# A change to a kernel

A Trainium2 kernel in raw Bass. Each change is traced through the code before it is run; then its result is given, and at the end why.

## The inputs

The reference program's inputs, by name, type and shape:

~~~text
x: float32 [8, 256, 256]
ctx_768: float32 [8, 120, 192]
L0_xattn_W_proj: float32 [192, 256]
L0_xattn_b_proj: float32 [256]
L0_xattn_g_state: float32 [256]
L0_xattn_beta_state: float32 [256]
L0_xattn_g_input: float32 [256]
L0_xattn_beta_input: float32 [256]
L0_xattn_g_out: float32 [256]
L0_xattn_beta_out: float32 [256]
L0_xattn_W_u: float32 [512, 256]
L0_xattn_b_u: float32 [256]
L0_xattn_W_r: float32 [512, 256]
L0_xattn_b_r: float32 [256]
L0_xattn_W_n: float32 [512, 256]
L0_xattn_b_n: float32 [256]
L1_xattn_ln1_g: float32 [256]
L1_xattn_ln1_b: float32 [256]
L1_xattn_a1_Wq: float32 [256, 1024]
L1_xattn_a1_Wk: float32 [256, 1024]
L1_xattn_a1_Wv: float32 [256, 1024]
L1_xattn_a1_Wo: float32 [1024, 256]
L1_xattn_a1_bo: float32 [256]
L1_xattn_ln2_g: float32 [256]
L1_xattn_ln2_b: float32 [256]
L1_xattn_a2_Wq: float32 [256, 1024]
L1_xattn_a2_Wk: float32 [192, 1024]
L1_xattn_a2_Wv: float32 [192, 1024]
L1_xattn_a2_Wo: float32 [1024, 256]
L1_xattn_a2_bo: float32 [256]
L1_xattn_ln3_g: float32 [256]
L1_xattn_ln3_b: float32 [256]
L1_xattn_ff_Wp: float32 [256, 2048]
L1_xattn_ff_bp: float32 [2048]
L1_xattn_ff_Wo: float32 [1024, 256]
L1_xattn_ff_bo: float32 [256]
~~~

## The kernel

This version passes the check below. Parts that the changes do not touch are left out, as marked.

~~~python
from collections import namedtuple
from contextlib import ExitStack
import concourse.bass as bass
from concourse import mybir
F32 = mybir.dt.float32
F32R = mybir.dt.float32r
ALU = mybir.AluOpType
ACT = mybir.ActivationFunctionType
AX = mybir.AxisListType
B, S, D = 8, 256, 256
SC, DC = 120, 192
HEADS, DH = 16, 64
PAIRS = HEADS // 2
FF = 1024
KT = D // 128
NT = S // 128
EPS = 1e-5
L0B = 2
# ... lines 19 to 24 stand in the diff
         "L1_xattn_ln1_g", "L1_xattn_ln1_b", "L1_xattn_ln2_g", "L1_xattn_ln2_b",
         "L1_xattn_ln3_g", "L1_xattn_ln3_b"]
NPC = KT * len(PCOLS) + 2 * FF // 128
ROWS = ["L0_xattn_b_proj", "L0_xattn_g_out", "L0_xattn_beta_out", "L1_xattn_a1_bo", "L1_xattn_a2_bo", "L1_xattn_ff_bo"]
WSETS = [["L0_xattn_W_proj", "L0_xattn_W_r", "L0_xattn_W_u", "L0_xattn_W_n"],
# ... lines 30 to 32 left out
KTILES = {"L0_xattn_W_proj": 2, "L0_xattn_W_r": 4, "L0_xattn_W_u": 4, "L0_xattn_W_n": 4,
# ... lines 34 to 36 left out
NCOL = {w: D if w.startswith("L0") or w.endswith("Wo") else 2 * FF if w.endswith("Wp") else HEADS * DH for w in KTILES}
WIDTH = {w: KTILES[w] * NCOL[w] for w in KTILES}
WCHUNKS = [-(-sum(WIDTH[w] for w in ws) // CH) for ws in WSETS]
HALF = CH // 2
AT = {"L0_xattn_W_proj": 0, "L0_xattn_W_r": 512, "L0_xattn_W_u": 1536, "L0_xattn_W_n": 2560,
# ... lines 42 to 57 stand in the diff
       columns(A2W + "q", 1), columns(A2W + "v", 1), whole(2, 6, 2048), whole(2, 7, 3072)] \
    + [whole(3, c, 4096 + c * CH) for c in range(4)] + [whole(3, 4, 0), whole(3, 5, 1024)]
Phase = namedtuple("Phase", "n cols gamma beta bias wo")
A1 = Phase(1, S, "L1_xattn_ln1_g", "L1_xattn_ln1_b", "L1_xattn_a1_bo", "L1_xattn_a1_Wo")
A2 = Phase(2, SC, "L1_xattn_ln2_g", "L1_xattn_ln2_b", "L1_xattn_a2_bo", "L1_xattn_a2_Wo")
FFN = Phase(3, 0, "L1_xattn_ln3_g", "L1_xattn_ln3_b", "L1_xattn_ff_bo", "L1_xattn_ff_Wo")
STEPS = 2 * B * PAIRS
# ... lines 65 to 80 left out
def build(nc, x, ctx_p, weights, params, rows, ident_in, x1_dram, x2_dram, x3_dram, out):
    es = ExitStack()
    with es:
        def sb(name, shape, dt=F32, where=es):
            return where.enter_context(nc.sbuf_tensor(name, shape, dt))
        def sem(name):
# ... lines 87 to 93 stand in the diff
        neg_half = sb("neg_half", [128, L0T])
        ve = sb("var_eps", [128, L0T])
        ve2 = sb("var_eps2", [128, L0T])
        negm = sb("neg_mean", [128, L0T])
# ... lines 98 to 116 left out
        with ExitStack() as l0:
            rb0 = sb("l0_rows_bc", [128, 3, D], where=l0)
            negmx = sb("l0_neg_mean_x", [128, L0T], where=l0)
            nmrx = sb("l0_neg_mean_rstd_x", [128, L0T], where=l0)
            x0 = sb("l0_x", [128, 2, L0T, D], where=l0)
            c0 = sb("l0_ctx", [SC, 2, L0B, D], where=l0)
            xTf = sb("l0_xT", [128, 2, KT, L0T * 128], where=l0)
# ... lines 124 to 130 stand in the diff
            tkh = sb("l0_tok_hi", [SC, L0B, D], F32R, where=l0)
            tkl = sb("l0_tok_lo", [SC, L0B, D], F32R, where=l0)
            nm0 = sb("l0_negmax", [128, L0T], where=l0)
            nms0 = sb("l0_negmax_scaled", [128, L0T], where=l0)
            sum0 = sb("l0_sum", [128, L0T], where=l0)
            e2 = sb("l0_eps_sum2", [128, L0T], where=l0)
            p0 = sb("l0_p", [128, L0T, SC], where=l0)
            pTh0 = sb("l0_pT_hi", [SC, L0T * 128], F32R, where=l0)
            pTl0 = sb("l0_pT_lo", [SC, L0T * 128], F32R, where=l0)
            rt = sb("l0_rhat", [128, L0T, D], where=l0)
            xh0 = sb("l0_xhat", [128, L0T, D], where=l0)
            psf = sb("l0_psT", [128, KT, L0T * 128], where=l0)
            psh = sb("l0_psT_hi", [128, KT, L0T * 128], F32R, where=l0)
            psl = sb("l0_psT_lo", [128, KT, L0T * 128], F32R, where=l0)
            inf = sb("l0_inT", [128, KT, L0T * 128], where=l0)
            inh = sb("l0_inT_hi", [128, KT, L0T * 128], F32R, where=l0)
            inl = sb("l0_inT_lo", [128, KT, L0T * 128], F32R, where=l0)
            tr = sb("l0_tanh_r", [128, KT, L0T * 128], where=l0)
            rph = sb("l0_rps_hi", [128, KT, L0T * 128], F32R, where=l0)
            rpl = sb("l0_rps_lo", [128, KT, L0T * 128], F32R, where=l0)
            tu = sb("l0_tanh_u", [128, KT, L0T * 128], where=l0)
            keep = sb("l0_keep", [128, KT, L0T * 128], where=l0)
            cand = sb("l0_cand", [128, KT, L0T * 128], where=l0)
            x1o = sb("l0_out", [128, L0T, D], where=l0)
        with ExitStack() as l1:
            xin = sb("x_in", [128, NT, D], where=l1)
            xhat = sb("xhat", [128, NT, D], where=l1)
            hf = xhat
            xb = sb("x_plus_bias", [128, 2, NT, D], where=l1)
            hh = sb("hT_hi", [128, 2, KT, S], F32R, where=l1)
            hl = sb("hT_lo", [128, 2, KT, S], F32R, where=l1)
            xo = sb("x_out", [128, NT, D], where=l1)
            with ExitStack() as att:
                qkh = sb("qkT_hi", [128, PAIRS, 2, S], F32R, where=att)
                qkl = sb("qkT_lo", [128, PAIRS, 2, S], F32R, where=att)
                vv = sb("v_hi_lo", [128, NT, HEADS * VW], F32R, where=att)
                p = sb("p", [128, 2, 2, NT * S], where=att)
                pTh = sb("pT_hi", [128, 2, 2, NT * S], F32R, where=att)
                pTl = sb("pT_lo", [128, 2, 2, NT * S], F32R, where=att)
                negmax = sb("negmax", [128, 2, NT, 2], where=att)
                expsum = sb("expsum", [128, 2, NT, 2], where=att)
                rs = sb("rsum", [128, 2, NT * 2], where=att)
                rT = sb("rsumT", [128, 2, S], where=att)
                ob = sb("oT_low_values", [128, S], where=att)
                of = sb("oT", [128, 2, S], where=att)
                on = sb("oT_scaled", [128, S], where=att)
                oh = sb("oT_hi", [128, PAIRS, S], F32R, where=att)
# ... lines 178 to 184 stand in the diff
            fu = p[:, 0, 1, :].rearrange("p (a n) -> p a n", a=2)
            fh = qkh[:, :, 0, :]
            fl = qkl[:, :, 0, :]
        bank = [es.enter_context(nc.psum_tensor(f"bank{i}", [128, 512], F32)) for i in range(8)]
# ... lines 189 to 193 left out
        staged = [sem(f"weights_staged{i}") for i in range(STAGES)]
        w_hi_ready = sem("w_hi_ready")
        w_ready = sem("w_ready")
        z = {n: sem("l0_" + n) for n in (
            "x_in0", "x_in1", "c_in0", "c_in1", "rows_in", "xT", "cT", "xT_full", "xT_hi", "xT_split", "cT_hi", "cT_split", "stats",
            "rstd", "xhat", "tokT", "tok", "tokT_hi", "tokT_split", "tok_full", "tok_hi", "tok_split", "scores",
            "negmax", "exp", "pT", "pT_hi", "pT_split", "routed", "rstats", "rrstd", "rhat", "psT", "ps_full",
            "ps_hi", "ps_split", "inT", "in_full", "in_hi", "in_split", "gate_r", "tanh_r", "rps", "rps_hi",
            "rps_split", "gate_u", "tanh_u", "kept", "gate_n", "cand", "new_step", "new", "new_tok", "ostats", "orstd",
            "ohat", "scaled", "out", "stored")}
        y = {n: sem("l1_" + n) for n in (
            "in", "xb", "stats", "rstd", "xhat", "hT", "h_full", "h_hi", "h_split", "out", "stored", "c_in", "cT",
            "cT_hi", "cT_lo", "qk", "qk_hi", "qk_lo", "v", "v_hi", "v_lo", "scores", "negmax", "exp", "rsum",
            "rsum_row", "rT", "pT", "pT_hi", "pT_lo", "o", "o_low", "o_sum", "o_norm", "o_hi", "o_lo", "wo", "up", "gelu", "glu",
            "f_hi", "f_lo", "down")}
        NI = B // L0B
        sums_dram = nc.dram_tensor("rsums_dram", (2, 2, S), F32, kind="Internal").ap()
        def wcols(name, kt, lo_col, n):
            a = AT[name] + kt * NCOL[name] + lo_col
            return WH[:, a:a + n], WL[:, a:a + n]
        def load_weights(sp, first, last):
# ... lines 215 to 237 stand in the diff
            else:
                nc.vector.tensor_tensor(dst, src, hi, ALU.subtract).then_inc(w_ready, 1)
        def v_bank(b, c):
            return bank[7 if b < B or c == 0 else 3]
        def v_rows(b):
            return 128 if b < B else SC
        def v_src(b, c):
            return v_bank(b, c)[0:v_rows(b), :].rearrange("p (g e d) -> p g e d", g=4, e=2)
        def v_dst(b, c, low):
            part = vv[0:v_rows(b), c // 2, c % 2 * 4 * 2 * VW:(c % 2 + 1) * 4 * 2 * VW]
            part = part.rearrange("p (g s d) -> p g s d", g=4, s=4)
            return part[:, :, 1:3, :] if low else part[:, :, 0:4:3, :]
        def first_c():
            return bank[4][:, :].rearrange("p (k n) -> p k n", k=KT)[:, :, 0:L0B * SC]
        def first_tokT():
            return bank[4][:, :].rearrange("p (k n) -> p k n", k=KT)[:, :, 0:L0B * SC]
        def c_src():
            return bank[7][:, :].rearrange("p (k n) -> p k n", k=KT)[:, :, 0:SC]
        def k_bank(b, c):
            return bank[3 if c == 1 or b == B else 7]
        def k_src(b, c, e):
            return k_bank(b, c)[e * DH:(e + 1) * DH, 0:4 * SC].rearrange("p (g n) -> p g n", g=4)
# ... lines 260 to 267 left out
        def score_bank(G, e):
            return bank[(2 * G + e) % 3 if G < STEPS // 2 else G % 3]
        def scores_at(G, e, t):
            if G < STEPS // 2:
                return score_bank(G, e)[:, t * S:(t + 1) * S]
            return score_bank(G, e)[:, t * S + e * SC:t * S + (e + 1) * SC]
        def cols_of(G):
            return S if G < STEPS // 2 else SC
# ... lines 276 to 279 left out
        def _(sp):
            for a in (z, y):
                sp.sem_inc(a["stored"], 16)
            def batches(dram, first, n):
                return dram[bass.ds(first, n), :, :].rearrange("b (t p) d -> p (b t) d", p=128)
            def load_x(it):
                if it >= 2:
                    sp.wait_ge(z["xT"], it - 1)
                    sp.wait_ge(z["xhat"], it - 1)
                sp.dma_start(x0[:, it % 2, :, :], batches(x, it * L0B, L0B)).then_inc(z[f"x_in{it % 2}"], 16)
            def load_c(it):
# ... lines 291 to 297 stand in the diff
            load_c(0)
            sp.dma_start(ident[:, :], ident_in).then_inc(consts_in, 16)
            load_x(0)
            sp.dma_start(pp[:, :], params).then_inc(consts_in, 16)
            load_weights(sp, 0, 1)
            for i in range(len(ROWS)):
                sp.dma_start(row(ROWS[i]), rows[i:i + 1, :].partition_broadcast(128)).then_inc(z["rows_in"], 16)
            load_weights(sp, 1, STAGES)
            load_x(1)
            load_c(1)
            load_weights(sp, STAGES, 12 - STAGES)
# ... lines 309 to 312 left out
            load_weights(sp, 12 - STAGES, 12)
            for it in range(NI):
                store_first(it)
            sp.wait_ge(z["stored"], 16 * (NI + 1))
            source = (x1_dram, x2_dram, x3_dram)
            result = (x2_dram, x3_dram, out)
            def load(b):
                if b >= 1:
                    sp.wait_ge(y["xb"], b)
                    sp.wait_ge(y["xhat"], b * NT)
                if b >= B:
                    sp.wait_ge(y["stored"], 16 * (b - B + 2))
                sp.dma_start(xin[:, :, :], batches(source[b // B], b % B, 1)).then_inc(y["in"], 16)
# ... lines 326 to 342 stand in the diff
                for e in range(2):
                    sp.dma_start(rT[e * DH:(e + 1) * DH, G % 2, :], sums_dram[G % 2, e:e + 1, :].partition_broadcast(DH)
                                 ).then_inc(y["rT"], 16)
            load(0)
            load_context(B)
# ... lines 348 to 354 stand in the diff
                    load(b + 2)
                if i == 5 and B < b + 2 < 2 * B:
                    load_context(b + 2)
                if b == 1 and i < 4:
                    load_weights(sp, 12 + i, 13 + i)
                if b == B - 1 and i >= 2 and i < 6:
                    load_weights(sp, 14 + i, 15 + i)
                if b == B + 1 and i < 4:
# ... lines 363 to 368 stand in the diff
                    load(b + 2)
                store(b)
            sp.wait_ge(y["stored"], 16 * (3 * B + 1))
        @block.gpsimd
        def _(pool):
            nc.gpsimd.memset(neg_half[:, :], -0.5).then_inc(neg_half_ready, 1)
            pool.wait_ge(neg_half_ready, 1)
            def scale_and_shift(inv, var, shift, nm, stats, done, it):
                pool.wait_ge(stats, it + 1)
                nc.gpsimd.tensor_tensor(inv[:, :], var[:, :], neg_half[:, :], ALU.pow).then_inc(done, 1)
                pool.wait_ge(done, 2 * it + 1)
                nc.gpsimd.tensor_tensor(shift[:, :], nm[:, :], inv[:, :], ALU.mult).then_inc(done, 1)
# ... lines 381 to 388 left out
            def gain_out(it):
# ... lines 390 to 392 left out
                nc.gpsimd.tensor_tensor(x1o[:, :, :], x1o[:, :, :],
                                        row("L0_xattn_g_out").unsqueeze(1).broadcast_to([128, L0T, D]),
                                        ALU.mult).then_inc(z["scaled"], 1)
                pool.wait_ge(z["scaled"], it + 1)
                nc.gpsimd.tensor_tensor(x1o[:, :, :], x1o[:, :, :],
                                        row("L0_xattn_beta_out").unsqueeze(1).broadcast_to([128, L0T, D]),
# ... lines 399 to 434 left out
            def split_o(G):
                pool.wait_ge(y["o_sum"], G + 1)
                pool.wait_ge(y["rT"], 32 * (G + 1))
                if G >= 1:
                    pool.wait_ge(y["o_lo"], G)
                nc.gpsimd.tensor_tensor(on[:, :].rearrange("p (t q) -> p t q", t=NT),
                                        of[:, G % 2, :].rearrange("p (t q) -> p t q", t=NT),
                                        rT[:, G % 2, :].rearrange("p (q t) -> p t q", t=NT),
                                        ALU.mult).then_inc(y["o_norm"], 1)
                pool.wait_ge(y["o_norm"], G + 1)
                nc.gpsimd.tensor_tensor(oh[:, G % PAIRS, :], on[:, :], ones[:, :], ALU.mult).then_inc(y["o_hi"], 1)
                pool.wait_ge(y["o_hi"], G + 1)
                nc.gpsimd.tensor_tensor(ol[:, G % PAIRS, :], on[:, :], oh[:, G % PAIRS, :].bitcast(F32),
                                        ALU.subtract).then_inc(y["o_lo"], 1)
# ... lines 449 to 467 left out
        def _(act):
# ... lines 469 to 478 left out
            def hi_context(it):
                act.wait_ge(z["cT"], it + 1)
                nc.scalar.copy(cTh[:, :, :], first_c()).then_inc(z["cT_hi"], 1)
# ... lines 482 to 496 left out
            def hi_pT(it):
                act.wait_ge(z["pT"], it + 1)
                nc.scalar.copy(pTh0[:, :], bank[2][0:SC, :]).then_inc(z["pT_hi"], 1)
# ... lines 500 to 596 left out
            def round_context(b):
                act.wait_ge(y["cT"], b - B + 1)
                nc.scalar.copy(ch[:, :, :], c_src()).then_inc(y["cT_hi"], 1)
# ... lines 600 to 609 left out
            def round_pT(G):
                r, n = (128, NT * S) if cols_of(G) == S else (SC, S)
                for e in range(2):
                    act.wait_ge(y["pT"], 2 * G + e + 1)
                    nc.scalar.copy(pTh[0:r, G % 2, e, 0:n], bank[4 + e][0:r, 0:n]).then_inc(y["pT_hi"], 1)
            def copy_low_values(G):
                act.wait_ge(y["o"], G + 1)
                if G >= 1:
                    act.wait_ge(y["o_sum"], G)
                nc.scalar.copy(ob[0:DH, :], bank[6][DH:128, 0:S])
                nc.scalar.copy(ob[DH:128, :], bank[6][0:DH, S:2 * S]).then_inc(y["o_low"], 1)
# ... lines 621 to 668 left out
            def step_cross(G):
# ... lines 670 to 690 left out
                if b == B and i in (3, 4):
                    act.wait_ge(y["wo"], B)
# ... lines 693 to 696 left out
            def feed_forward(b):
                it = b - 2 * B
                for j in range(FF // 128):
                    act.wait_ge(y["up"], it * 8 + j + 1)
                    if 8 * it + j >= 2:
                        act.wait_ge(y["glu"], it * 8 + j - 1)
                    nc.scalar.activation(gl[:, j % 2, :], bank[j % 4][:, S:2 * S], ACT.Gelu,
                                         bias=pp[:, NPC - 8 + j:NPC - 7 + j]).then_inc(y["gelu"], 1)
# ... lines 705 to 712 left out
            def round_f(it, j):
                act.wait_ge(y["glu"], it * 8 + j + 1)
# ... lines 715 to 727 left out
            for G in range(STEPS // 2):
                step_self(G)
            for G in range(STEPS // 2, STEPS):
# ... lines 731 to 734 left out
        def _(dve):
            dve.wait_ge(consts_in, 16 * 2)
            def statistics(src, dst, n, sm, base):
                for t in range(n):
                    nc.vector.bn_stats(st6[:, t, :], src(t)).then_inc(sm, 1)
                dve.wait_ge(sm, base + n)
                apart(dve)
                for t in range(n):
                    nc.vector.bn_aggr(dst[:, t, :], st6[:, t, :]).then_inc(sm, 1)
                dve.wait_ge(sm, base + 2 * n)
                for t in range(n):
                    nc.vector.tensor_scalar(dst[:, t, 1:2], dst[:, t, 1:2], EPS, None, ALU.add).then_inc(sm, 1)
            def normalise(dst, src, stat, inv, n, done):
                for t in range(n):
                    nc.vector.tensor_scalar(dst(t), src(t), stat[:, t, 0:1], inv[:, t:t + 1],
                                            ALU.subtract, ALU.mult).then_inc(done, 1)
            steps = 0
            def moments(src, dst):
                nonlocal steps
                for t in range(L0T):
                    last = nc.vector.bn_stats(st6[:, t, :], src(t))
# ... lines 756 to 758 left out
                for t in range(L0T):
                    last = nc.vector.bn_aggr(dst[:, t, :], st6[:, t, :])
# ... lines 761 to 770 left out
            def lo_xT(it):
                for kt in range(KT):
                    dve.wait_ge(z["xT_hi"], KT * it + kt + 1)
                    last = nc.vector.tensor_tensor(xTl[:, kt, :], bank[(5, 0)[kt]][:, :], xTh[:, kt, :].bitcast(F32),
                                                   ALU.subtract)
# ... lines 776 to 783 stand in the diff
                    last = nc.vector.scalar_tensor_tensor(out=tTl[:, m, :], in0=first_tokT()[:, m, :],
                                                          scalar=pcol("L0_xattn_b_proj", m),
                                                          in1=tTh[:, m, :].bitcast(F32), op0=ALU.add, op1=ALU.subtract)
                last.then_inc(z["tokT_split"], 1)
            def full_tokens(it):
# ... lines 789 to 791 left out
                nc.vector.tensor_tensor(tkf[:, :, :], bank[4][0:SC, :].rearrange("p (b n) -> p b n", b=L0B),
                                        row("L0_xattn_b_proj")[0:SC].unsqueeze(1).broadcast_to([SC, L0B, D]),
                                        ALU.add).then_inc(z["tok_full"], 1)
            def lo_tokens(it):
                dve.wait_ge(z["tok_hi"], it + 1)
                nc.vector.tensor_tensor(tkl[:, :, :], tkf[:, :, :], tkh[:, :, :].bitcast(F32),
                                        ALU.subtract).then_inc(z["tok_split"], 1)
            def max_first(it):
# ... lines 800 to 803 left out
                nc.vector.tensor_scalar(nms0[:, :], nm0[:, :], D ** -0.5, None, ALU.mult).then_inc(z["negmax"], 1)
            def lo_pT(it):
                dve.wait_ge(z["pT_hi"], it + 1)
                nc.vector.tensor_tensor(pTl0[:, :], bank[2][0:SC, :], pTh0[:, :].bitcast(F32),
                                        ALU.subtract).then_inc(z["pT_split"], 1)
            def lo_state(it):
                for kt in range(KT):
                    dve.wait_ge(z["ps_hi"], KT * it + kt + 1)
                    last = nc.vector.tensor_tensor(psl[:, kt, :], psf[:, kt, :], psh[:, kt, :].bitcast(F32),
                                                   ALU.subtract)
                last.then_inc(z["ps_split"], 1)
            def lo_routed(it):
                for kt in range(KT):
                    dve.wait_ge(z["in_hi"], KT * it + kt + 1)
                    last = nc.vector.tensor_tensor(inl[:, kt, :], inf[:, kt, :], inh[:, kt, :].bitcast(F32),
                                                   ALU.subtract)
                last.then_inc(z["in_split"], 1)
            def routed_stats(it):
# ... lines 822 to 828 left out
                moments(lambda t: bank[(1, 3)[t // 2]][:, t % 2 * D:(t % 2 + 1) * D], mv2)
                nc.vector.tensor_scalar(negm2[:, :], mv2[:, :, 0], -1.0, None, ALU.mult)
                nc.vector.tensor_tensor(ve2[:, :], mv2[:, :, 1], e2[:, :], ALU.add).then_inc(z["rstats"], 1)
            def out_stats(it):
# ... lines 833 to 835 left out
                moments(lambda t: bank[(1, 3)[t // 2]][:, t % 2 * D:(t % 2 + 1) * D], mv)
                nc.vector.tensor_scalar(negm[:, :], mv[:, :, 0], -1.0, None, ALU.mult)
                nc.vector.tensor_scalar(ve[:, :], mv[:, :, 1], 4.0 * EPS, None, ALU.add).then_inc(z["ostats"], 1)
            def first_layer(it):
# ... lines 840 to 855 left out
                for m in range(KT):
                    dve.wait_ge(z["rps_hi"], it * KT + m + 1)
                    nc.vector.scalar_tensor_tensor(out=rpl[:, m, :], in0=tr[:, m, :], scalar=0.5,
                                                   in1=rph[:, m, :].bitcast(F32), op0=ALU.mult,
                                                   op1=ALU.subtract).then_inc(z["rps_split"], 1)
# ... lines 861 to 879 left out
                for m in range(KT):
# ... lines 881 to 885 left out
                    nc.vector.tensor_tensor(cand[:, m, :], cand[:, m, :], keep[:, m, :], ALU.subtract
# ... lines 887 to 917 left out
            def prepare_lo(b):
                dve.wait_ge(y["h_hi"], b + 1)
                nc.vector.tensor_tensor(hl[:, b % 2, :, :], hf[:, :, :], hh[:, b % 2, :, :].bitcast(F32),
# ... lines 921 to 928 stand in the diff
                    for e in range(2):
                        nc.vector.tensor_reduce(negmax[:, G % 2, :, e],
                                                score_bank(G, e)[:, :].rearrange("p (t n) -> p t n", t=NT),
# ... lines 932 to 935 left out
                        score_bank(G, 0)[:, :].rearrange("p (t n) -> p t n", t=NT)[:, :, 0:2 * SC]
                        .rearrange("p t (e n) -> p t e n", e=2), AX.X, ALU.max, negate=True
                    ).then_inc(y["negmax"], 2)
            def inverse_sums(G):
                dve.wait_ge(y["exp"], 2 * G + 2)
                if G >= 2:
                    dve.wait_ge(y["rsum_row"], 16 * (G - 1))
                nc.vector.reciprocal(rs[:, G % 2, :].rearrange("p (e t) -> p e t", e=2), expsum[:, G % 2, :, :].rearrange("p t e -> p e t")
                                     ).then_inc(y["rsum"], 1)
            def pT_low(G):
                r, n = (128, NT * S) if cols_of(G) == S else (SC, S)
                for e in range(2):
                    dve.wait_ge(y["pT_hi"], 2 * G + e + 1)
                    nc.vector.tensor_tensor(pTl[0:r, G % 2, e, 0:n], bank[4 + e][0:r, 0:n],
                                            pTh[0:r, G % 2, e, 0:n].bitcast(F32),
                                            ALU.subtract).then_inc(y["pT_lo"], 1)
            def add_low_values(G):
                dve.wait_ge(y["o_low"], G + 1)
                if G >= 2:
                    dve.wait_ge(y["o_norm"], G - 1)
                nc.vector.tensor_tensor(of[0:DH, G % 2, :], bank[6][0:DH, 0:S], ob[0:DH, :], ALU.add)
                nc.vector.tensor_tensor(of[DH:128, G % 2, :], bank[6][DH:128, S:2 * S], ob[DH:128, :], ALU.add
                                        ).then_inc(y["o_sum"], 1)
            def residual(b):
                dve.wait_ge(y["xb"], b + 1)
                dve.wait_ge(y["stored"], 16 * (b + 1))
                if b < 2 * B:
                    dve.wait_ge(y["wo"], b + 1)
                else:
                    dve.wait_ge(y["down"], 8 * (b - 2 * B + 1))
                for t in range(NT):
                    acc = bank[7][:, t * D:(t + 1) * D] if b < 2 * B else bank[7 - t][:, 0:D]
                    last = nc.vector.tensor_tensor(xo[:, t, :], acc, xb[:, b % 2, t, :], ALU.add)
                last.then_inc(y["out"], 1)
            def self_low(b, g):
                dve.wait_ge(y["qk_hi"], products_until(b, g))
                nc.vector.tensor_tensor(qkl[:, g, :, :], qk_src(), qkh[:, g, :, :].bitcast(F32),
                                        ALU.subtract).then_inc(y["qk_lo"], 1)
            def keys_low(b, c):
                dve.wait_ge(y["qk_hi"], key_product(b, c))
                for e in range(2):
                    last = nc.vector.tensor_tensor(k_dst(kdl, c, e), k_src(b, c, e), k_dst(kdh, c, e).bitcast(F32),
                                                   ALU.subtract)
                last.then_inc(y["qk_lo"], 1)
            def queries_low(b, c):
                dve.wait_ge(y["qk_hi"], query_product(b, c))
                nc.vector.tensor_tensor(qkl[:, 2 * c:2 * c + 2, 0, :], q_src(b, c),
                                        qkh[:, 2 * c:2 * c + 2, 0, :].bitcast(F32),
                                        ALU.subtract).then_inc(y["qk_lo"], 1)
            def values_low(b, c):
                dve.wait_ge(y["v_hi"], value_product(b, c))
                nc.vector.tensor_tensor(v_dst(b, c, True), v_src(b, c), v_dst(b, c, False).bitcast(F32),
                                        ALU.subtract).then_inc(y["v_lo"], 1)
# ... lines 989 to 1077 left out
            def f_low(it, j):
                dve.wait_ge(y["f_hi"], it * 8 + j + 1)
                nc.vector.tensor_tensor(fl[:, j, :], fu[:, j % 2, :], fh[:, j, :].bitcast(F32),
                                        ALU.subtract).then_inc(y["f_lo"], 1)
            def feed_forward(b):
                it = b - 2 * B
                for j in range(FF // 128):
                    dve.wait_ge(y["gelu"], it * 8 + j + 1)
                    if 8 * it + j >= 2:
                        dve.wait_ge(y["f_lo"], it * 8 + j - 1)
                    nc.vector.scalar_tensor_tensor(out=fu[:, j % 2, :], in0=bank[j % 4][:, 0:S],
                                                   scalar=pp[:, NPC - 16 + j:NPC - 15 + j], in1=gl[:, j % 2, :],
                                                   op0=ALU.add, op1=ALU.mult).then_inc(y["glu"], 1)
                    if j >= 1:
                        f_low(it, j - 1)
                    if it == 0 and j == 1:
                        add_low_values(STEPS - 1)
# ... lines 1095 to 1121 left out
            for G in range(STEPS // 2):
                step_self(G)
            for G in range(STEPS // 2, STEPS):
# ... lines 1125 to 1128 left out
        def _(pe):
            def product(dst, terms):
                n = len(terms)
                for i, ((lh, ll), (rh, rl)) in enumerate(terms):
                    nc.tensor.matmul(dst, lh, rh, start=(i == 0), stop=False)
                    nc.tensor.matmul(dst, lh, rl, start=False, stop=False)
# ... lines 1135 to 1140 stand in the diff
                    pe.wait_ge(z["ps_full"], KT * it)
                for t in range(L0T):
                    for kt in range(KT):
                        last = nc.tensor.transpose(bank[(5, 0)[kt]][:, t * 128:(t + 1) * 128],
# ... lines 1145 to 1151 stand in the diff
                    for kt in range(KT):
                        last = nc.tensor.transpose(bank[4][:, kt * 256 + c * SC:kt * 256 + (c + 1) * SC],
                                                   c0[:, it % 2, c, kt * 128:(kt + 1) * 128], ident[0:SC, 0:SC])
                last.then_inc(z["cT"], 1)
# ... lines 1156 to 1172 stand in the diff
                pe.wait_ge(z["tokT_split"], it + 1)
                if it >= 1:
                    pe.wait_ge(z["pT_split"], it)
                for t in range(L0T):
                    tt, cc = slice(t * 128, (t + 1) * 128), slice(t // NT * SC, (t // NT + 1) * SC)
                    last = product(bank[2][:, t * 128:t * 128 + SC],
                                   [((xTh[:, kt, tt], xTl[:, kt, tt]), (tTh[:, kt, cc], tTl[:, kt, cc]))
                                    for kt in range(KT)])
                last.then_inc(z["scores"], 1)
            def first_pT(it):
# ... lines 1183 to 1185 left out
                last.then_inc(z["pT"], 1)
            def first_routed(it):
# ... lines 1188 to 1193 left out
                for t in range(L0T):
                    tt = slice(t * 128, (t + 1) * 128)
                    last = product(bank[(1, 3)[t // 2]][:, t % 2 * D:(t % 2 + 1) * D],
                                   [((pTh0[:, tt], pTl0[:, tt]), (tkh[:, t // NT, :], tkl[:, t // NT, :]))])
                last.then_inc(z["routed"], 1)
            def state_T(it):
# ... lines 1200 to 1203 left out
                for t in range(L0T):
                    for kt in range(KT):
                        last = nc.tensor.transpose(bank[(5, 0)[kt]][:, t * 128:(t + 1) * 128],
                                                   xh0[:, t, kt * 128:(kt + 1) * 128], ident[:, :])
# ... lines 1208 to 1215 left out
            def new_T(it):
                pe.wait_ge(z["new"], KT * (it + 1))
                pe.wait_ge(z["in_full"], KT * min(it + 2, NI))
                for t in range(L0T):
                    for kt in range(KT):
                        last = nc.tensor.transpose(
                            bank[(1, 3)[t // 2]][:, t % 2 * D + kt * 128:t % 2 * D + (kt + 1) * 128],
# ... lines 1223 to 1284 left out
            def prepare(b, bk):
                pe.wait_ge(y["xhat"], NT * (b + 1))
                for t in range(NT):
                    for kt in range(KT):
                        last = nc.tensor.transpose(bank[bk][:, kt * S + t * 128:kt * S + (t + 1) * 128],
# ... lines 1290 to 1296 stand in the diff
                last.then_inc(y["cT"], 1)
            def scores(G):
                b, g = divmod(G, PAIRS)
                if 1 <= G < STEPS // 2:
                    pe.wait_ge(y["exp"], 2 * G - 1)
                if G >= STEPS // 2:
                    pe.wait_ge(y["exp"], max(STEPS, 2 * G - 4))
# ... lines 1304 to 1306 left out
                for t in range(NT):
                    tt = slice(t * 128, (t + 1) * 128)
                    if b < B:
                        for n, (lhs, rhs) in enumerate(((qkh, qkh), (qkh, qkl), (qkl, qkh))):
# ... lines 1311 to 1315 left out
                    else:
                        last = product(score_bank(G, 0)[:, t * S:t * S + 2 * SC],
                                       [((qkh[:, g, 0, tt], qkl[:, g, 0, tt]), (kdh[:, g, :], kdl[:, g, :]))])
                last.then_inc(y["scores"], 1)
            def transpose_p(G):
                cols = cols_of(G)
                for e in range(2):
                    pe.wait_ge(y["exp"], 2 * G + e + 1)
                    if G >= 1:
                        pe.wait_ge(y["pT_lo"], 2 * G + e - 1)
# ... lines 1326 to 1331 left out
                    last.then_inc(y["pT"], 1)
            def weighted_values(G):
# ... lines 1334 to 1336 left out
                if G >= 1:
                    pe.wait_ge(y["o_sum"], G)
                pe.wait_ge(y["pT_lo"], 2 * G + 2)
                pe.wait_ge(y["v_lo"], values_until(b, g))
                for e in range(2):
                    dst = bank[6][:, e * S:(e + 1) * S]
                    for j in range(tiles):
                        vs = vv[0:r, j, (2 * g + e) * VW:(2 * g + e + 1) * VW]
                        pc = slice(j * S, (j + 1) * S)
                        nc.tensor.matmul(dst, vs, pTh[0:r, G % 2, e, pc], start=(j == 0), stop=False)
                        last = nc.tensor.matmul(dst, vs, pTl[0:r, G % 2, e, pc], start=False, stop=(j == tiles - 1))
                last.then_inc(y["o"], 1)
            def project_out(b, first, last_g):
# ... lines 1350 to 1356 left out
                for g in range(first, last_g):
                    pe.wait_ge(y["o_lo"], b * PAIRS + g + 1)
                    for t in range(NT):
                        tt = slice(t * 128, (t + 1) * 128)
                        wh, wl = wcols(phase_of(b).wo, g, 0, D)
                        dst = bank[7][:, t * D:(t + 1) * D]
                        nc.tensor.matmul(dst, oh[:, g, tt], wh, start=(g == 0 and t == 0), stop=False)
                        nc.tensor.matmul(dst, oh[:, g, tt], wl, start=False, stop=False)
                        last = nc.tensor.matmul(dst, ol[:, g, tt], wh, start=False,
                                                stop=(g == PAIRS - 1 and t == NT - 1))
                if last_g == PAIRS:
                    last.then_inc(y["wo"], 1)
            def hidden(b):
                return [(hh[:, b % 2, kt, :], hl[:, b % 2, kt, :]) for kt in range(KT)]
            def project_self(b, g):
# ... lines 1372 to 1377 left out
                for i, w in enumerate((A1W + "q", A1W + "k")):
                    last = product(bank[3][:, i * S:(i + 1) * S],
                                   [(wcols(w, kt, g * 128, 128), h[kt]) for kt in range(KT)])
                last.then_inc(y["qk"], 1)
            def project_values(b, c):
                if value_product(b, c) >= 2:
                    pe.wait_ge(y["v_lo"], value_product(b, c) - 1)
                if b < B:
# ... lines 1386 to 1390 left out
                    left = [(hh[:, b % 2, kt, tt], hl[:, b % 2, kt, tt]) for kt in range(KT)]
                else:
                    pe.wait_ge(y["cT_lo"], b - B + 1)
                    pe.wait_ge(y["qk_lo"], (query_product(b, 0) if b == B else key_product(b, 0)) if c == 0
# ... lines 1395 to 1404 stand in the diff
                    pe.wait_ge(y["qk_lo"], key_product(b, c) - 1)
# ... lines 1406 to 1414 stand in the diff
                if c == 0:
                    pe.wait_ge(y["v_lo"], values_until(b - 1, 7))
                else:
                    pe.wait_ge(y["qk_lo"], query_product(b, c) - 1)
# ... lines 1419 to 1421 left out
                for g in range(2):
                    last = product(q_bank(b, c)[:, g * S:(g + 1) * S],
                                   [(wcols(A2W + "q", kt, (2 * c + g) * 128, 128), h[kt]) for kt in range(KT)])
# ... lines 1425 to 1461 left out
            def step_cross(G):
                b, i = divmod(G, PAIRS)
                more = b + 1 < 2 * B
                if G + 1 < STEPS:
# ... lines 1466 to 1494 left out
            def feed_forward(b):
# ... lines 1496 to 1499 left out
                for j in range(FF // 128):
                    if 8 * it + j >= 4:
                        pe.wait_ge(y["glu"], it * 8 + j - 3)
# ... lines 1503 to 1506 left out
                    last.then_inc(y["up"], 1)
# ... lines 1508 to 1520 left out
            def down(it, j):
                pe.wait_ge(y["f_lo"], it * 8 + j + 1)
                for t in range(NT):
                    tt = slice(t * 128, (t + 1) * 128)
                    wh, wl = wcols("L1_xattn_ff_Wo", j, 0, D)
                    dst = bank[7 - t][:, 0:D]
# ... lines 1527 to 1532 left out
            pe.wait_ge(y["cT_lo"], 1)
# ... lines 1534 to 1546 left out
def kernel(**inputs):
# ... lines 1548 to 1555 left out
        kt = -(-k // 128)
# ... lines 1557 to 1560 left out
    for ws, n in zip(WSETS, WCHUNKS):
        packed = _np.zeros((128, n * CH), f32)
        at = 0
# ... lines 1564 to 1584 left out
~~~

## The check

Each version is built for the chip and then run in the instruction-level simulator with its race detector on. The run must end, and the outputs must be finite and agree with the reference within bounds. A version can fail by a data race, a semaphore race, a deadlock, NaN or inf, wrong values, a read of memory that it has not written, or a refusal by the build. The simulator fills memory that was never written with NaN and refuses most reads of bytes that still belong to an earlier tile.

## Change 1, to the kernel above

~~~diff
--- before.py
+++ after.py
@@ -19,6 +19,7 @@
 L0T = L0B * NT
 CH = 1024
 STAGES = 4
+RC = DC - 128
 VW = 2 * DH
 PCOLS = ["L0_xattn_g_state", "L0_xattn_beta_state", "L0_xattn_g_input", "L0_xattn_beta_input",
          "L0_xattn_b_u", "L0_xattn_b_r", "L0_xattn_b_n", "L0_xattn_b_proj",
@@ -42,16 +43,21 @@
       "L1_xattn_a1_Wv": 0, "L1_xattn_a1_Wo": 2048, "L1_xattn_a1_Wq": 4096, "L1_xattn_a1_Wk": 6144,
       "L1_xattn_a2_Wv": 0, "L1_xattn_a2_Wo": 2048, "L1_xattn_a2_Wq": 4096, "L1_xattn_a2_Wk": 6144,
       "L1_xattn_ff_Wp": 4096, "L1_xattn_ff_Wo": 0}
+A1W, A2W = "L1_xattn_a1_W", "L1_xattn_a2_W"
 Unit = namedtuple("Unit", "src at width half scaled")
 def whole(phase, chunk, at):
     c = sum(WCHUNKS[:phase]) + chunk
-    return Unit(((c, 0), (c, HALF)), at, CH, 0, False)
+    return Unit(((c, 0, HALF, 0, False), (c, HALF, HALF, HALF, False)), at, CH, 0, False)
 def columns(name, half):
     phase = [name in ws for ws in WSETS].index(True)
     c = sum(WCHUNKS[:phase]) + 2 * WSETS[phase].index(name)
-    return Unit(((c, half * HALF), (c + 1, half * HALF)), AT[name], 2 * CH, half, name.endswith("Wq"))
-A1W, A2W = "L1_xattn_a1_W", "L1_xattn_a2_W"
-UNITS = [whole(0, c, c * CH) for c in range(4)] \
+    twice = name in (A2W + "k", A2W + "v")
+    return Unit(((c, half * HALF, HALF, 0, False), (c + 1, half * HALF, HALF, HALF, twice)),
+                AT[name], 2 * CH, half, name.endswith("Wq"))
+def staged_until(n):
+    return sum(16 * sum(1 + twice for *_, twice in UNITS[m].src) for m in range(n % STAGES, n + 1, STAGES))
+FIRST = Unit(((0, 0, D, 0, False), (0, D, D, D, True), (0, 2 * D, HALF, HALF, False)), 0, CH, 0, False)
+UNITS = [FIRST] + [whole(0, c, c * CH) for c in range(1, 4)] \
     + [columns(A1W + "q", 0), columns(A1W + "k", 0), columns(A1W + "q", 1), columns(A1W + "k", 1)] \
     + [columns(A1W + "v", 0), columns(A1W + "v", 1), whole(1, 6, 2048), whole(1, 7, 3072)] \
     + [columns(A2W + "v", 0), columns(A2W + "k", 0), columns(A2W + "q", 0), columns(A2W + "k", 1),
@@ -87,7 +93,7 @@
             return es.enter_context(nc.semaphore(name))
         WH = sb("w_hi", [128, 8 * CH], F32R)
         WL = sb("w_lo", [128, 8 * CH], F32R)
-        stage = sb("w_stage", [128, STAGES, 2, HALF])
+        stage = sb("w_stage", [128, STAGES, CH])
         pp = sb("params_pp", [128, NPC])
         rb = sb("rows_bc", [128, 3, D])
         ident = sb("ident", [128, 128])
@@ -124,7 +130,7 @@
             xTh = sb("l0_xT_hi", [128, KT, L0T * 128], F32R, where=l0)
             xTl = sb("l0_xT_lo", [128, KT, L0T * 128], F32R, where=l0)
             cTh = sb("l0_cT_hi", [128, KT, L0B * SC], F32R, where=l0)
-            cTl = sb("l0_cT_lo", [128, KT, L0B * SC], F32R, where=l0)
+            cTl = sb("l0_cT_lo", [128, L0B * SC], F32R, where=l0)
             tTh = sb("l0_tokT_hi", [128, KT, L0B * SC], F32R, where=l0)
             tTl = sb("l0_tokT_lo", [128, KT, L0B * SC], F32R, where=l0)
             tkf = sb("l0_tok", [SC, L0B, D], where=l0)
@@ -178,7 +184,7 @@
                 ol = sb("oT_lo", [128, PAIRS, S], F32R, where=att)
                 cin = sb("ctx_in", [SC, D], where=att)
                 ch = sb("cT_hi", [128, KT, SC], F32R, where=att)
-                cl = sb("cT_lo", [128, KT, SC], F32R, where=att)
+                cl = sb("cT_lo", [128, SC], F32R, where=att)
             kdh = qkh[:, :, 1, 0:2 * SC]
             kdl = qkl[:, :, 1, 0:2 * SC]
             gl = p[:, 0, 0, :].rearrange("p (a n) -> p a n", a=2)
@@ -215,23 +221,28 @@
             for n in range(first, last):
                 if n >= STAGES:
                     sp.wait_ge(w_ready, n - STAGES + 1)
-                for i, (c, col) in enumerate(UNITS[n].src):
-                    sp.dma_start(stage[:, n % STAGES, i, :], weights[c][:, col:col + HALF]).then_inc(staged[n % STAGES], 16)
+                for c, col, width, at, twice in UNITS[n].src:
+                    dst, src, done = stage[:, n % STAGES, at:at + width], weights[c][:, col:col + width], staged[n % STAGES]
+                    if twice:
+                        sp.dma_start(dst[0:RC, :], src[0:RC, :]).then_inc(done, 16)
+                        sp.dma_start(dst[RC:2 * RC, :], src[0:RC, :]).then_inc(done, 16)
+                    else:
+                        sp.dma_start(dst, src).then_inc(done, 16)
         def unit_of(buf, n):
             u = UNITS[n]
             part = buf[:, u.at:u.at + u.width].rearrange("p (a n) -> p a n", a=2)
             return part[:, :, u.half * HALF:(u.half + 1) * HALF]
         def weights_hi(act, n):
-            act.wait_ge(staged[n % STAGES], 32 * (n // STAGES + 1))
-            src, dst = stage[:, n % STAGES, :, :], unit_of(WH, n)
+            act.wait_ge(staged[n % STAGES], staged_until(n))
+            src, dst = stage[:, n % STAGES, :].rearrange("p (a n) -> p a n", a=2), unit_of(WH, n)
             if UNITS[n].scaled:
                 nc.scalar.mul(dst, src, DH ** -0.5).then_inc(w_hi_ready, 1)
             else:
                 nc.scalar.copy(dst, src).then_inc(w_hi_ready, 1)
         def weights_lo(dve, n):
-            dve.wait_ge(staged[n % STAGES], 32 * (n // STAGES + 1))
+            dve.wait_ge(staged[n % STAGES], staged_until(n))
             dve.wait_ge(w_hi_ready, n + 1)
-            src, dst, hi = stage[:, n % STAGES, :, :], unit_of(WL, n), unit_of(WH, n).bitcast(F32)
+            src, dst, hi = stage[:, n % STAGES, :].rearrange("p (a n) -> p a n", a=2), unit_of(WL, n), unit_of(WH, n).bitcast(F32)
             if UNITS[n].scaled:
                 nc.vector.scalar_tensor_tensor(out=dst, in0=src, scalar=DH ** -0.5, in1=hi,
                                                op0=ALU.mult, op1=ALU.subtract).then_inc(w_ready, 1)
@@ -291,7 +302,8 @@
                 if it >= 2:
                     sp.wait_ge(z["cT"], it - 1)
                 csrc = ctx_p[bass.ds(it * L0B, L0B), :, :].rearrange("b s d -> s b d")
-                sp.dma_start(c0[:, it % 2, :, :], csrc).then_inc(z[f"c_in{it % 2}"], 16)
+                sp.dma_start(c0[:, it % 2, :, 0:DC], csrc[:, :, 0:DC]).then_inc(z[f"c_in{it % 2}"], 16)
+                sp.dma_start(c0[:, it % 2, :, DC:D], csrc[:, :, 128:DC]).then_inc(z[f"c_in{it % 2}"], 16)
             def store_first(it):
                 sp.wait_ge(z["out"], it + 1)
                 sp.dma_start(batches(x1_dram, it * L0B, L0B), x1o[:, :, :]).then_inc(z["stored"], 16)
@@ -326,17 +338,19 @@
             def load_context(b):
                 if b > B:
                     sp.wait_ge(y["cT"], b - B)
-                sp.dma_start(cin[:, :], ctx_p[bass.ds(b - B, 1), :, :].rearrange("b s d -> (b s) d")
-                             ).then_inc(y["c_in"], 16)
+                csrc = ctx_p[bass.ds(b - B, 1), :, :].rearrange("b s d -> (b s) d")
+                sp.dma_start(cin[:, 0:DC], csrc[:, 0:DC]).then_inc(y["c_in"], 16)
+                sp.dma_start(cin[:, DC:D], csrc[:, 128:DC]).then_inc(y["c_in"], 16)
             def store(b):
                 sp.wait_ge(y["out"], b + 1)
                 sp.dma_start(batches(result[b // B], b % B, 1), xo[:, :, :]).then_inc(y["stored"], 16)
-            def spread_sums(G):
+            def send_sums(G):
                 sp.wait_ge(y["rsum"], G + 1)
                 if G >= 2:
                     sp.wait_ge(y["rT"], 32 * (G - 1))
                 sp.dma_start(sums_dram[G % 2, :, :].rearrange("e (q t) -> q e t", t=NT),
                              rs[:, G % 2, :].rearrange("q (e t) -> q e t", e=2)).then_inc(y["rsum_row"], 16)
+            def spread_sums(G):
                 sp.wait_ge(y["rsum_row"], 16 * (G + 1))
                 if G >= 2:
                     sp.wait_ge(y["o_norm"], G - 1)
@@ -348,7 +362,9 @@
             load(1)
             for G in range(STEPS):
                 b, i = divmod(G, PAIRS)
-                spread_sums(G)
+                send_sums(G)
+                if G >= 1:
+                    spread_sums(G - 1)
                 if i == 3 and b >= 1:
                     store(b - 1)
                 if i == 4:
@@ -363,6 +379,7 @@
                     load_weights(sp, 20 + i, 21 + i)
                 if b == 2 * B - 1 and i in (6, 7):
                     load_weights(sp, 18 + i, 19 + i)
+            spread_sums(STEPS - 1)
             store(2 * B - 1)
             for b in range(2 * B, 3 * B):
                 if b + 2 < 3 * B:
@@ -776,8 +793,9 @@
                 last.then_inc(z["xT_split"], 1)
             def lo_context(it):
                 dve.wait_ge(z["cT_hi"], it + 1)
-                nc.vector.tensor_tensor(cTl[:, :, :], first_c(), cTh[:, :, :].bitcast(F32),
-                                        ALU.subtract).then_inc(z["cT_split"], 1)
+                nc.vector.tensor_tensor(cTl[:, :], first_c()[:, 0, :], cTh[:, 0, :].bitcast(F32), ALU.subtract)
+                nc.vector.tensor_tensor(cTh[RC:2 * RC, 1, :], first_c()[RC:2 * RC, 1, :],
+                                        cTh[RC:2 * RC, 1, :].bitcast(F32), ALU.subtract).then_inc(z["cT_split"], 1)
             def lo_tokensT(it):
                 dve.wait_ge(z["tokT_hi"], it + 1)
                 for m in range(KT):
@@ -921,8 +939,9 @@
                                         ALU.subtract).then_inc(y["h_split"], 1)
             def context_low(b):
                 dve.wait_ge(y["cT_hi"], b - B + 1)
-                nc.vector.tensor_tensor(cl[:, :, :], c_src(), ch[:, :, :].bitcast(F32),
-                                        ALU.subtract).then_inc(y["cT_lo"], 1)
+                nc.vector.tensor_tensor(cl[:, :], c_src()[:, 0, :], ch[:, 0, :].bitcast(F32), ALU.subtract)
+                nc.vector.tensor_tensor(ch[RC:2 * RC, 1, :], c_src()[RC:2 * RC, 1, :],
+                                        ch[RC:2 * RC, 1, :].bitcast(F32), ALU.subtract).then_inc(y["cT_lo"], 1)
             def row_max(G):
                 dve.wait_ge(y["scores"], G + 1)
                 if cols_of(G) == S:
@@ -1135,6 +1154,12 @@
                     last = nc.tensor.matmul(dst, ll, rh, start=False, stop=(i == n - 1))
                 return last
             pe.wait_ge(consts_in, 16 * 2)
+            def context_product(dst, w, x, weights_stay):
+                (wh0, wl0), (wh1, wl1), (xh0, xl0, x1) = *w, x
+                pairs = ((wh0, xh0), (wh0, xl0), (wl0, xh0), (wh1, x1), (wl1, x1))
+                for i, (a, c) in enumerate(pairs):
+                    last = nc.tensor.matmul(dst, *((a, c) if weights_stay else (c, a)), start=(i == 0), stop=(i == 4))
+                return last
             def first_xT(it):
                 pe.wait_ge(z[f"x_in{it % 2}"], 16 * (it // 2 + 1))
                 if it >= 1:
@@ -1145,7 +1170,7 @@
                                                    x0[:, it % 2, t, kt * 128:(kt + 1) * 128], ident[:, :])
                 last.then_inc(z["xT"], 1)
             def first_cT(it):
-                pe.wait_ge(z[f"c_in{it % 2}"], 16 * (it // 2 + 1))
+                pe.wait_ge(z[f"c_in{it % 2}"], 32 * (it // 2 + 1))
                 if it >= 1:
                     pe.wait_ge(z["tok_full"], it)
                 for c in range(L0B):
@@ -1156,17 +1181,17 @@
             def first_tokensT(it):
                 pe.wait_ge(z["cT_split"], it + 1)
                 for m in range(KT):
-                    last = product(bank[4][:, m * 256:m * 256 + L0B * SC],
-                                   [(wcols("L0_xattn_W_proj", kt, m * 128, 128), (cTh[:, kt, :], cTl[:, kt, :]))
-                                    for kt in range(KT)])
+                    last = context_product(bank[4][:, m * 256:m * 256 + L0B * SC],
+                                           [wcols("L0_xattn_W_proj", kt, m * 128, 128) for kt in range(KT)],
+                                           (cTh[:, 0, :], cTl[:, :], cTh[:, 1, :]), True)
                 last.then_inc(z["tokT"], 1)
             def first_tokens(it):
                 pe.wait_ge(z["tokT_split"], it + 1)
                 for c in range(L0B):
                     cc = slice(c * SC, (c + 1) * SC)
-                    last = product(bank[4][0:SC, c * D:(c + 1) * D],
-                                   [((cTh[:, kt, cc], cTl[:, kt, cc]), wcols("L0_xattn_W_proj", kt, 0, D))
-                                    for kt in range(KT)])
+                    last = context_product(bank[4][0:SC, c * D:(c + 1) * D],
+                                           [wcols("L0_xattn_W_proj", kt, 0, D) for kt in range(KT)],
+                                           (cTh[:, 0, cc], cTl[:, cc], cTh[:, 1, cc]), False)
                 last.then_inc(z["tok"], 1)
             def first_scores(it):
                 pe.wait_ge(z["xT_split"], it + 1)
@@ -1290,7 +1315,7 @@
                                                    xhat[:, t, kt * 128:(kt + 1) * 128], ident[:, :])
                 last.then_inc(y["hT"], 1)
             def context(b):
-                pe.wait_ge(y["c_in"], 16 * (b - B + 1))
+                pe.wait_ge(y["c_in"], 32 * (b - B + 1))
                 for kt in range(KT):
                     last = nc.tensor.transpose(bank[7][:, kt * 256:kt * 256 + SC], cin[:, kt * 128:(kt + 1) * 128],
                                                ident[0:SC, 0:SC])
@@ -1395,10 +1420,13 @@
                                else query_product(b, 3))
                     if b == B:
                         pe.wait_ge(w_ready, (13, 18)[c])
-                    left = [(ch[:, kt, :], cl[:, kt, :]) for kt in range(KT)]
-                name = (A1W if b < B else A2W) + "v"
-                product(v_bank(b, c)[0:v_rows(b), :],
-                        [(left[kt], wcols(name, kt, c % 2 * 512, 512)) for kt in range(KT)]).then_inc(y["v"], 1)
+                w = [wcols((A1W if b < B else A2W) + "v", kt, c % 2 * 512, 512) for kt in range(KT)]
+                dst = v_bank(b, c)[0:v_rows(b), :]
+                if b < B:
+                    last = product(dst, list(zip(left, w)))
+                else:
+                    last = context_product(dst, w, (ch[:, 0, :], cl[:, :], ch[:, 1, :]), False)
+                last.then_inc(y["v"], 1)
             def project_keys(b, c):
                 pe.wait_ge(y["cT_lo"], b - B + 1)
                 if c == 1 or b == B:
@@ -1406,9 +1434,9 @@
                 if b == B:
                     pe.wait_ge(w_ready, (14, 16)[c])
                 for g in range(4):
-                    last = product(k_bank(b, c)[:, g * SC:(g + 1) * SC],
-                                   [(wcols(A2W + "k", kt, (4 * c + g) * 128, 128), (ch[:, kt, :], cl[:, kt, :]))
-                                    for kt in range(KT)])
+                    last = context_product(k_bank(b, c)[:, g * SC:(g + 1) * SC],
+                                           [wcols(A2W + "k", kt, (4 * c + g) * 128, 128) for kt in range(KT)],
+                                           (ch[:, 0, :], cl[:, :], ch[:, 1, :]), True)
                 last.then_inc(y["qk"], 1)
             def project_queries(b, c):
                 pe.wait_ge(y["h_split"], b + 1)
~~~

### Trace

1. The diff in order:
   - `RC = DC - 128` = 64 is added.
   - `Unit.src` gains width, offset and `twice`. `staged_until` and `FIRST` are new, and `A1W, A2W` move up.
   - `stage` becomes `[128, STAGES, CH]`.
   - `cTl` and `cl` lose their KT dim.
   - `load_weights` sends rows 0:64 twice where `twice` holds, and both converters wait on `staged_until(n)`.
   - `load_c` and `load_context` become two DMAs each.
   - `spread_sums` is split into `send_sums(G)` and a delayed `spread_sums(G-1)`, with one more after the loop.
   - `lo_context` and `context_low` write low values into partitions 64:128 of `cTh[:, 1]` and `ch[:, 1]`.
   - `context_product` replaces `product` for context projections, and the `c_in` waits go from 16 to 32 per load.

2. Module names. `columns` reads `A2W` and `AT`, both defined above it. `FIRST` needs D, HALF and CH, all defined. `staged_until` is called only in the build, after `UNITS` exists. `for *_, twice in UNITS[m].src` takes the fifth field. This closes.

3. Weight placement.
   - `FIRST` covers chunk 0: columns 0:256 are `W_proj` kt 0, 256:512 are kt 1 (NCOL is 256), and 512:1024 begin `W_r` at AT 512. Only kt 1 is duplicated.
   - For A2 k and v, chunk c holds kt 0 (1024 columns) and c+1 holds kt 1. Only the second entry has `twice`, at stage offset 512. `unit_of` maps a=1 to the kt 1 half.
   - Rows 0:64 and 64:128 together write all 128 partitions, so no stage byte stays unwritten. Both k halves and both v halves go through `columns`. A2 q is not duplicated, which is right because it multiplies hidden values.

4. Staged counts.
   - n=0: 16·(1+2+1) = 64, and the code issues four DMAs.
   - n=4: 64+32 = 96. A duplicated unit adds 48, from three DMAs.
   - Slot reuse waits for `w_ready >= n - STAGES + 1`, and the DVE increments it only after its own wait for all of the old slot's DMAs. Each threshold is therefore the full total issued on that semaphore at that time. The ACT read is covered, since `weights_lo` waits `w_hi_ready`.

5. Context input. `c0` columns 0:192 take features 0:192, and columns 192:256 take features 128:192, 64 wide. Transposing columns 128:256 puts those features on partitions 0:63 and again on 64:127. `cin` is alike. Two DMAs give 32 per load. `load_c(2)` waits `cT >= 1`, which PE signals after waiting for 32 on `c_in0`, so the loads do not mix. `load_context` waits `cT` in the same way. The slices stay inside the previously copied width of 256.

6. In-place low half. Question: does something read `cTh[64:128, 1]` between hi and lo? ACT writes all of `cTh` and signals `cT_hi`. DVE waits for it, subtracts at equal partitions 64:128 element by element, and signals `cT_split`. PE reads only after that. Next trip, ACT waits `cT`, which PE issues after its earlier matmuls and after `tok_full`. The two DVE instructions touch disjoint planes, and the increment rides on the second of a strict FIFO engine. One input is PSUM and one SBUF, both starting at 64; the output goes to SBUF. `ch` follows the same chain through `y["cT"]`, `cT_hi` and `cT_lo`. This closes.

7. Arithmetic. `context_product` on kt 0 gives wh·xh + wh·xl + wl·xh. On kt 1, x1 holds hi above and lo below while the weights repeat, so wh1·x1 = wh·(xh+xl) and wl1·x1 = wl·(xh+xl). That is the old sum plus wl·xl. Start is at i=0 and stop at i=4. For `weights_stay` False the stationary side is the context `[128,120]`, giving 120 output rows, which matches `bank[4][0:SC]` and `v_rows`. The unpack `*w, x` has three items. Each group opens after the previous group in its bank has ended. For b < B, `zip(left, w)` rebuilds the old terms.

8. Delayed sums, deadlock. Iteration 0 sends 0. Iteration 1 sends 1, then spreads 0. Iteration G sends G after `rT >= 32*(G-1)`; spreads 0..G-2 have been issued, exactly that count, so it is reachable. Question: can rsum G+1 need `o_norm` of G, which now waits for that send? `add_low_values(G+1)` needs `o_norm >= G`, hence split G-1 only. `inverse_sums(G+1)` waits exp and `rsum_row >= 16*G`, sends 0..G-1. The printed waits form no cycle. The order of `residual` and `project_out` in the step functions is left out. Stores at i=3 need spreads long issued. The last spread follows the loop, so pair 127 gets its rT.

9. Delayed sums, data. `sums_dram[G%2]` is rewritten after the spreads of G-2 complete. `rs[G%2]` is rewritten after `rsum_row >= 16*(G-1)`. `rT[G%2]` waits `o_norm`. All keep depth two.

10. Can another send meet the `rsum_row` wait? At G=1, send 1 is issued before `spread_sums(0)` waits for 16, and nothing printed requires send 0 to have landed. The Trainium skill's DMA page warns that two in-flight DMAs on one semaphore can fill each other's count, since the engines finish independently. Formerly each send was waited for before the next. This is a real weakening, also for the DVE wait in `inverse_sums`.

11. How it compares with the starting code, as evidence about what the check tolerates: there `spread_sums(G)` could follow `spread_sums(G-1)` with only `rT >= 32*(G-1)` and `o_norm >= G-1` behind it, while `split_o(G-1)` waits `32*G`. In the printed lines those two spreads also share `rT`, both from the SP queue, and that version passed. In the new loop, `send_sums(G+1)` waits `rT >= 32*G` before `spread_sums(G)`, which tightens `rT`; only the final pair, 126 and 127, keeps the old looseness. This does not make step 10 safe on the chip, but it suggests same-queue DMAs sharing a count are accepted. In time, two sends are one attention step apart.

12. Weighing. Layout, counts, in-place split and arithmetic all close. The riskiest new access is the spread of G-1 reading `sums_dram` behind `sp.wait_ge(y["rsum_row"], 16 * (G + 1))` (G being the spread's own index) with the next send in flight. That line closes it only if sends on one queue complete in order. The forecast leans to a pass, with a semaphore race as the main alternative.

Verdict before the run: it passes the check (chance of passing: 60 in 100).

### Result

The version failed with a semaphore race.

~~~text
SemaphoreRace: SP (I-134) waits for semaphore $195 l1_rsum_row >= 16, which can be met by SP (I-130) (incremented it to 16) and also by SP (I-132) (incremented it to 32): on hardware the wait may pass after either.
~~~

## Trying a fix

Step 10 found it: I-130 and I-132 are sends 0 and 1, both on `l1_rsum_row`, so `>= 16` cannot tell them apart. One semaphore per parity keeps the delayed spread. At the tail, spreads 126 and 127 likewise share `rT`; a wait must separate them.

~~~diff
--- before.py
+++ after.py
@@ -211,5 +211,5 @@
             "in", "xb", "stats", "rstd", "xhat", "hT", "h_full", "h_hi", "h_split", "out", "stored", "c_in", "cT",
             "cT_hi", "cT_lo", "qk", "qk_hi", "qk_lo", "v", "v_hi", "v_lo", "scores", "negmax", "exp", "rsum",
-            "rsum_row", "rT", "pT", "pT_hi", "pT_lo", "o", "o_low", "o_sum", "o_norm", "o_hi", "o_lo", "wo", "up", "gelu", "glu",
+            "rsum_row0", "rsum_row1", "rT", "pT", "pT_hi", "pT_lo", "o", "o_low", "o_sum", "o_norm", "o_hi", "o_lo", "wo", "up", "gelu", "glu",
             "f_hi", "f_lo", "down")}
         NI = B // L0B
@@ -350,7 +350,7 @@
                     sp.wait_ge(y["rT"], 32 * (G - 1))
                 sp.dma_start(sums_dram[G % 2, :, :].rearrange("e (q t) -> q e t", t=NT),
-                             rs[:, G % 2, :].rearrange("q (e t) -> q e t", e=2)).then_inc(y["rsum_row"], 16)
+                             rs[:, G % 2, :].rearrange("q (e t) -> q e t", e=2)).then_inc(y[f"rsum_row{G % 2}"], 16)
             def spread_sums(G):
-                sp.wait_ge(y["rsum_row"], 16 * (G + 1))
+                sp.wait_ge(y[f"rsum_row{G % 2}"], 16 * (G // 2 + 1))
                 if G >= 2:
                     sp.wait_ge(y["o_norm"], G - 1)
@@ -380,4 +380,5 @@
                 if b == 2 * B - 1 and i in (6, 7):
                     load_weights(sp, 18 + i, 19 + i)
+            sp.wait_ge(y["rT"], 32 * (STEPS - 1))
             spread_sums(STEPS - 1)
             store(2 * B - 1)
@@ -959,5 +960,5 @@
                 dve.wait_ge(y["exp"], 2 * G + 2)
                 if G >= 2:
-                    dve.wait_ge(y["rsum_row"], 16 * (G - 1))
+                    dve.wait_ge(y[f"rsum_row{G % 2}"], 16 * (G // 2))
                 nc.vector.reciprocal(rs[:, G % 2, :].rearrange("p (e t) -> p e t", e=2), expsum[:, G % 2, :, :].rearrange("p t e -> p e t")
                                      ).then_inc(y["rsum"], 1)
~~~

Send G + 2 reuses the semaphore of send G only after SP has waited for send G, so neither `spread_sums` nor `inverse_sums` can count a later send. The tail wait needs spreads 0 to 126, all issued by then. New risks are one more semaphore and the parity counts, which agree with the number of earlier sends. A deadlock through the left-out step order, hidden by the first stop, is the main doubt; a pass is likelier. Chance of passing: 83 in 100.

The patched version passed the check.

The run confirms that the patched version passes the check, without trying it on a chip. It cures the fault: each parity's count now names one send, for SP and for the DVE, while send G still precedes spread G - 1. What it gives up is the overlap of spreads 126 and 127. "a wait must separate them" is read from the printed lines: no run reported that pair, and the tail hunk was not tested alone.

## Why change 1 failed

The Trainium skill's DMA page gives the deciding rule: the engines that carry a DMA finish independently, so two DMAs in flight on one semaphore can fill each other's count. Before the change, each send was followed directly by SP's wait for its own full count, so no second send was in flight.

On a chip, spread 0 could read stale `sums_dram[0]`. That is a real hazard, though the frequency was not run.

The trace in hindsight. Step 10 found the exact pair and cited the rule, but step 11 argued it away: "it suggests same-queue DMAs sharing a count are accepted". That rested on an apparent overlap on `rT` in a kernel whose step functions are partly left out. Its "with only" is false: SP's waits on `rsum` and `rsum_row` also stood between those two spreads. Whether the left-out lines order the spreads through `rsum` is not shown. Step 12 then made safety depend on queue completion order, which the skill's DMA page denies. Step 9 is also false where it takes `rsum_row >= 16*(G-1)` as proof that the older send has finished reading `rs`: at G=2, sends 0 and 1 could both contribute to that count.

The end of the loop held a second likely semaphore race. Step 11 says that the final pair "keeps the old looseness", but the old loop put send 127, and SP's wait for it, between spreads 126 and 127. The change moves that send ahead of both, so the two spreads can be in flight together while `split_o(126)` waits for `rT` >= 4064. The message does not name this pair, and the failing version was not run past the first race. The patched version adds `sp.wait_ge(y["rT"], 32 * (STEPS - 1))`, which separates them.

To carry over. When a DMA is moved ahead of the wait for the previous DMA on the same semaphore, check every wait on that count, buffer reuse included, for two transfers in flight. Issuing both from one queue does not order their completions.
